# Loop peeling and revised wait thresholds in the expert-weight prefetch, the shared-expert down projection and the sorted-block pipeline

A Trainium2 kernel in raw Bass, reviewed for correctness before it was run.

## The reference

~~~python
import numpy as np
import jax
import jax.numpy as jnp
def _softmax(x, axis=-1):
    return jax.nn.softmax(x, axis=axis)
def _gelu(x):
    return jax.nn.gelu(x, approximate=True)
def _silu(x):
    return jax.nn.silu(x)
def _sigmoid(x):
    return jax.nn.sigmoid(x)
def _layernorm(x, axis=-1, eps=1e-05):
    m = jnp.mean(x, axis=axis, keepdims=True)
    v = jnp.var(x, axis=axis, keepdims=True)
    return (x - m) / jnp.sqrt(v + eps)
def _scatter_add(tgt, idx, src, axis=0):
    return tgt.at[idx].add(src)
def _segment_sum(src, seg, n):
    return jax.ops.segment_sum(src, seg, n)
kernel_name = 'mk_adaln_d1_jaxref_r4_f8030c'
def setup_inputs(seed: int=0):
    np.random.seed(seed)
    _w = jnp.asarray
    def _L0_attn_setup():
        import jax, jax.numpy as jnp
        import numpy as np
        BATCH, SEQ, D_MODEL, D_STATE = (4, 1024, 512, 256)
        key = jax.random.key(seed)
        kx, kb, kc = jax.random.split(key, 3)
        x = jax.random.normal(kx, (BATCH, SEQ, D_MODEL), dtype=jnp.float32)
        B = jax.random.normal(kb, (D_STATE, D_MODEL), dtype=jnp.float32) * 0.01
        C = jax.random.normal(kc, (D_MODEL, D_STATE), dtype=jnp.float32) * 0.01
        D = jnp.zeros((D_MODEL,), dtype=jnp.float32)
        return {'x': x, 'B': B, 'C': C, 'D': D}
    _L0_attn_in = _L0_attn_setup()
    def _L0_ffn_setup():
        import jax, jax.numpy as jnp
        import numpy as np
        E = 8
        K = 2
        DIM = 512
        INTER = 352
        N_SHARED = 2
        STD = 0.02
        key = jax.random.key(seed)
        ks = jax.random.split(key, 9)
        B, S = (2, 512)
        return {'x': jax.random.normal(ks[0], (B, S, DIM), dtype=jnp.float32), 'gate_w': jax.random.normal(ks[1], (E, DIM), dtype=jnp.float32) * STD, 'router_bias': jnp.zeros((E,), dtype=jnp.float32), 'W1': jax.random.normal(ks[2], (E, DIM, INTER), dtype=jnp.float32) * STD, 'W3': jax.random.normal(ks[3], (E, DIM, INTER), dtype=jnp.float32) * STD, 'W2': jax.random.normal(ks[4], (E, INTER, DIM), dtype=jnp.float32) * STD, 'sw1': jax.random.normal(ks[5], (N_SHARED * INTER, DIM), dtype=jnp.float32) * STD, 'sw3': jax.random.normal(ks[6], (N_SHARED * INTER, DIM), dtype=jnp.float32) * STD, 'sw2': jax.random.normal(ks[7], (DIM, N_SHARED * INTER), dtype=jnp.float32) * STD}
    _L0_ffn_in = _L0_ffn_setup()
    _L0_c = _w((lambda *s: np.random.randn(*s).astype(np.float32) * 0.05)(1, 512))
    _L0_wmod = _w((lambda *s: np.random.randn(*s).astype(np.float32) * 0.05)(512, 6 * 512) * 512 ** (-0.5))
    _d = {'L0_attn_x': _L0_attn_in['x'], 'L0_attn_B': _L0_attn_in['B'], 'L0_attn_C': _L0_attn_in['C'], 'L0_attn_D': _L0_attn_in['D'], 'L0_ffn_gate_w': _L0_ffn_in['gate_w'], 'L0_ffn_router_bias': _L0_ffn_in['router_bias'], 'L0_ffn_W1': _L0_ffn_in['W1'], 'L0_ffn_W3': _L0_ffn_in['W3'], 'L0_ffn_W2': _L0_ffn_in['W2'], 'L0_ffn_sw1': _L0_ffn_in['sw1'], 'L0_ffn_sw3': _L0_ffn_in['sw3'], 'L0_ffn_sw2': _L0_ffn_in['sw2'], 'L0_c': _L0_c, 'L0_wmod': _L0_wmod}
    _x0 = _d['L0_attn_x']
    _d['L0_attn_x'] = jax.random.normal(jax.random.fold_in(jax.random.key(seed), 1), (1, 2048, 512), dtype=_x0.dtype)
    del _x0
    return _d
def reference(L0_attn_x, L0_attn_B, L0_attn_C, L0_attn_D, L0_ffn_gate_w, L0_ffn_router_bias, L0_ffn_W1, L0_ffn_W3, L0_ffn_W2, L0_ffn_sw1, L0_ffn_sw3, L0_ffn_sw2, L0_c, L0_wmod):
    def _L0_attn_ref(x, B, C, D):
        import jax, jax.numpy as jnp
        import numpy as np
        BATCH, SEQ, D_MODEL, D_STATE = (4, 1024, 512, 256)
        state = jnp.tanh(jnp.einsum('bsd,nd->bsn', x, B))
        return jnp.einsum('bsn,dn->bsd', state, C) + D * x
    def _L0_ffn_ref(x, gate_w, router_bias, W1, W3, W2, sw1, sw3, sw2):
        import jax, jax.numpy as jnp
        import numpy as np
        E = 8
        K = 2
        DIM = 512
        INTER = 352
        N_SHARED = 2
        STD = 0.02
        B, S, D = x.shape
        X = x.reshape(-1, D)
        T = X.shape[0]
        logits = jnp.einsum('td,ed->te', X, gate_w)
        scores = jax.nn.sigmoid(logits)
        sel = scores + router_bias[None, :]
        _, idx = jax.lax.top_k(sel, K)
        w = jnp.take_along_axis(scores, idx, axis=1)
        w = w / jnp.clip(jnp.sum(w, axis=-1, keepdims=True), 1e-12)
        gate_full = jnp.zeros((T, E), dtype=w.dtype).at[jnp.arange(T)[:, None], idx].set(w)
        h1 = jnp.einsum('td,edh->eth', X, W1)
        h3 = jnp.einsum('td,edh->eth', X, W3)
        y = jnp.einsum('eth,ehd->etd', jax.nn.silu(h1) * h3, W2)
        out = jnp.einsum('etd,te->td', y, gate_full)
        shared = jnp.einsum('th,dh->td', jax.nn.silu(jnp.einsum('td,hd->th', X, sw1)) * jnp.einsum('td,hd->th', X, sw3), sw2)
        out = out + shared
        return out.reshape(B, S, D)
    x = L0_attn_x
    mod = (_silu(L0_c) @ L0_wmod).reshape(L0_c.shape[0], 6, 1, -1)
    sa, ca, ga, sb, cb, gb = (mod[:, 0], mod[:, 1], mod[:, 2], mod[:, 3], mod[:, 4], mod[:, 5])
    ga = (2 * (ga >= 0) - 1) * jnp.maximum(jnp.abs(ga), 0.25)
    gb = (2 * (gb >= 0) - 1) * jnp.maximum(jnp.abs(gb), 0.25)
    h = _layernorm(x, axis=-1) * (1 + ca) + sa
    x = x + ga * _L0_attn_ref(h, L0_attn_B, L0_attn_C, L0_attn_D)
    h = _layernorm(x, axis=-1) * (1 + cb) + sb
    x = x + gb * _L0_ffn_ref(h, L0_ffn_gate_w, L0_ffn_router_bias, L0_ffn_W1, L0_ffn_W3, L0_ffn_W2, L0_ffn_sw1, L0_ffn_sw3, L0_ffn_sw2)
    return x
_drawn_inputs = setup_inputs
def setup_inputs(seed=0):
    import zlib
    import numpy as np
    out = dict(_drawn_inputs(seed))
    spreads = {'L0_attn_D': (0.0, 0.325), 'L0_ffn_router_bias': (0.0, 0.8)}
    factors = {'L0_attn_B': 6.532,
     'L0_attn_C': 6.521,
     'L0_ffn_gate_w': 8.0,
     'L0_ffn_W1': 7.96,
     'L0_ffn_W3': 7.806,
     'L0_ffn_W2': 7.794,
     'L0_ffn_sw1': 3.999,
     'L0_ffn_sw3': 3.911,
     'L0_ffn_sw2': 3.904}
    for name, (base, spread) in spreads.items():
        noise = np.random.default_rng([zlib.crc32(name.encode()), seed]).standard_normal(out[name].shape)
        drawn = base * np.exp(spread * noise) if base else spread * noise
        out[name] = jnp.asarray(drawn.astype(out[name].dtype))
    for name, factor in factors.items():
        out[name] = (out[name] * factor).astype(out[name].dtype)
    return out
~~~

## The kernel before

This version passed the check below.

Parts that the change does not touch are left out, as marked.

~~~python
from contextlib import ExitStack
import concourse.bass as bass
from concourse import mybir
F32 = mybir.dt.float32
F32R = mybir.dt.float32r
BF16 = mybir.dt.bfloat16
I32 = mybir.dt.int32
U32 = mybir.dt.uint32
ALU = mybir.AluOpType
ACT = mybir.ActivationFunctionType
AX = mybir.AxisListType
P = 128
T, D, N, F, E = 2048, 512, 256, 352, 8
KD, KN = D // P, N // P
NT = T // P
NP = NT // 2
KF = -(-F // P)
FP = KF * P
UP = 2 * F
WSZ = KD * UP + KF * D
WDN = KD * UP
PIECES = [(0, WDN // 2), (WDN // 2, WDN), (WDN, WSZ)]
NW = len(PIECES)
SMAX = 2 * T // P + E
SMIN = 2 * T // P
R = T + P
PAD_ACT = 3
KR = 20
SHARED_A, SHARED_B = E + 1, E
EPS = 1e-5
BIG = 3.0e38
# ... lines 32 to 38 left out
CW = _at
TB_ROW, TB_OFF = 0, SMAX
TB_NEED = TB_OFF + SMAX + 1
TB_ORDER = TB_NEED + SMAX + 1
TB_FIN = TB_ORDER + E + 2
TB_N = TB_FIN + E + 2
TB_ITERS = TB_N + E
TB_JEND = TB_ITERS + 1
TB_PAR = TB_ITERS + 2
TBW = TB_PAR + E + 4
def build(nc, x, ccol, wmod, bt, ct, dvec, gwt, rb, w_all, consts, out):
    hs = nc.dram_tensor("hs_rows", (T, D), F32, kind="Internal").ap()
    xs = nc.dram_tensor("xs_rows", (E * R + P, D), F32, kind="Internal").ap()
    ys = nc.dram_tensor("ys_rows", (SMAX * P, D), F32, kind="Internal").ap()
    with ExitStack() as ctx:
        def sb(name, shape, dt=F32):
            return ctx.enter_context(nc.sbuf_tensor(name, shape, dt))
        def sem(name):
            return ctx.enter_context(nc.semaphore(name))
        bank = [ctx.enter_context(nc.psum_tensor(f"bank{i}", [P, 512], F32)) for i in range(8)]
# ... lines 59 to 99 left out
        rs2 = sb("rs2", [P, 2])
        sc = sb("sc", [P, NT, E])
        oh = [sb("oh1", [P, NT, E]), sb("oh2", [P, NT, E])]
        sel = sb("sel", [P, 2, E])
        ra = sb("ra", [P, 2, E])
# ... lines 105 to 109 left out
        idx4 = [sb(f"idx4{b}", [P, 4], U32) for b in range(2)]
        sw = sb("sw", [P, 2, NT])
        den = sb("den", [P, NT])
        wts = sb("wts", [P, NT, 2])
        pos = sb("pos", [P, NT, 2])
        nE = sb("nE", [P, E])
        idx = [[sb(f"idx{j}{k}", [P, 1], U32) for k in range(2)] for j in range(2)]
# ... lines 117 to 141 left out
        silb = [gbuf[:, k * P:(k + 1) * P] for k in range(KF)] + [big3[:, 0:P]]
        ring = [x_all[:, NT // 2 + r * KD:NT // 2 + (r + 1) * KD, :] for r in range(2)] + [
            raw[:, r * KD * D:(r + 1) * KD * D].rearrange("p (k n) -> p k n", k=KD) for r in range(2)]
        l_small = sem("l_small")
# ... lines 146 to 148 left out
        l_wm = [sem(f"l_wm{j}") for j in range(4)]
        l_w0 = [sem(f"l_w0{k}") for k in range(NW)]
        s_w0 = sem("s_w0")
        s_sil = sem("s_sil")
# ... lines 153 to 192 left out
        s_pad, s_pad_act = sem("s_pad"), sem("s_pad_act")
        w_hi, w_raw, w_ready = [sem(f"w_hi{k}") for k in range(NW)], sem("w_raw"), sem("w_ready")
        q = {}
        for sec in "ASC":
            for n in ("xt", "xhi", "xlo", "up", "silu", "g", "gt", "ghi", "glo", "dn", "y", "idx"):
                q[sec, n] = sem(f"{n}_{sec}")
            q[sec, "xin"] = [sem(f"xin{j}_{sec}") for j in range(2)]
            q[sec, "ydma"] = [sem(f"ydma{j}_{sec}") for j in range(2)]
        s_gath = [sem(f"s_gath{j}") for j in range(2)]
        s_c2, s_c3, s_c4 = sem("s_c2"), sem("s_c3"), sem("s_c4")
        block = ctx.enter_context(nc.Block())
        WM = [1, 0, 2, 4, 3, 5]
        def iterations(eng, body, first=0):
            for it in range(first, 4):
                body(it, it, it)
            with eng.Fori(4, NP) as it:
                body(it, 4, NP - 1)
            for it in range(NP, NP + 4):
                body(it, it, it)
        at = [0]
        def value(eng, v):
            if isinstance(v, int):
                return v
            at[0] += 1
            reg = eng.alloc_register(f"value{at[0]}")
            eng.reg_mov(reg, v)
            return reg
        def pairs_of_b(eng):
            return eng.value_load(ti[0:1, TB_ITERS:TB_ITERS + 1], min_val=NP - 2, max_val=SMAX // 2 - 2) + 2
        def is_last(lo):
            return int(lo == NP + 2)
        def live(lag, lo, hi):
            return lo - lag >= 0 and hi - lag < NP
        def pad(eng, first, end, done):
            eng.wait_ge(s_cnt, 1)
            for e in range(first, end):
                n = eng.value_load(ti[0:1, TB_N + e:TB_N + e + 1], min_val=0, max_val=T)
                eng.dma_start(xs[bass.ds(n + e * R, P), :], zrow[:, :]).then_inc(done, 16)
        def steps(eng, iters, step):
            for j in range(2):
                step(0, j, None, j == 0)
            with eng.Fori(1, iters) as i:
                for j in range(2):
                    step(i, j, None, False)
            for c in range(2):
                for j in range(2):
                    step(iters + c, j, c, False)
            with eng.Fori(2, NP - 1) as c:
                for j in range(2):
                    step(iters + c, j, c, False)
            for j in range(2):
                step(iters + (NP - 1), j, NP - 1, j == 1)
        @block.sync
        def _(sp):
            wm_v = wmod.rearrange("(k p) (j n) -> j p k n", p=P, j=6)
            x_v = x.rearrange("(g b p) d -> g p b d", b=4, p=P)
            def piece(i):
                if i >= 4:
                    sp.wait_ge(s_mod, i - 3)
                sp.dma_start(ring[i % 4], wm_v[WM[i]]).then_inc(l_wm[i % 4], 16)
            def tiles(g):
                sp.dma_start(x_all[:, 4 * g:4 * g + 4, :], x_v[g]).then_inc(l_x[g], 16)
            sp.dma_start(c_in[:, :], ccol).then_inc(l_small, 16)
            sp.dma_start(cst[:, :], consts).then_inc(l_small, 16)
            piece(0)
            piece(1)
            tiles(0)
            piece(2)
            sp.dma_start(btr, bt).then_inc(l_attn, 16)
            sp.dma_start(dbc, dvec.to_broadcast([P, D])).then_inc(l_attn, 16)
            sp.dma_start(cga[:, :, :], ct).then_inc(l_attn, 16)
            for i in range(3, 6):
                piece(i)
            sp.wait_ge(s_mod, 4)
            for k, (a, b) in enumerate(PIECES):
# ... lines 268 to 296 left out
            iterations(sp, body)
            def load(src, j, row):
                sp.dma_start(xin[:, j, :], src[bass.ds(row, P), :]).then_inc(q["S", "xin"][j], 16)
            pad(sp, 0, E - PAD_ACT, s_pad)
            sp.wait_ge(s_pad, 16 * (E - PAD_ACT + 2))
# ... lines 302 to 309 left out
            sp.wait_ge(s_tab, 1)
            iters = pairs_of_b(sp)
            def next_b(i, j):
                row = row_of(i * 2 + (j + 3))
                sp.wait_ge(q["S", "xt"], i * 2 + (j + 2))
                load(xs, 1 - j, row)
            def next_c(i, j, tile):
                sp.wait_ge(q["S", "xt"], i * 2 + (j + 2))
# ... lines 318 to 328 left out
            store_y(0, 0)
            with sp.Fori(1, iters - 2) as i:
                for j in range(2):
                    next_b(i, j)
                    store_y(i - 1 + j, 1 - j)
            next_b(iters - 2, 0)
            store_y(iters - 3, 1)
            for n in range(-3, 0):
                j = n % 2
                next_c(iters + (n - j) // 2, j, n + 3)
                store_y(iters + (n - j) // 2 - 1 + j, 1 - j)
            next_c(iters, 0, 3)
            store_y(iters - 1, 1)
            next_c(iters, 1, 4)
            store_out(0, 0)
            with sp.Fori(1, NP - 2) as c:
                for j in range(2):
                    next_c(iters + c, j, c * 2 + (j + 3))
                    store_out(c - 1 + j, 1 - j)
            next_c(iters + (NP - 2), 0, NT - 1)
            store_out(NP - 3, 1)
            for c in (NP - 2, NP - 1):
# ... lines 351 to 355 left out
        def _(pool):
# ... lines 357 to 359 left out
            pool.wait_ge(pchain, 3)
            def fetch(row, off, slot_free):
                pool.dma_start(raw[:, :], w_all[bass.ds(row * P, P), :]).then_inc(w_raw, 16)
                slot_free()
                for k, (a, b) in enumerate(PIECES):
                    pool.dma_start(whi[:, bass.ds(off + a, b - a)], w_all[bass.ds(row * P, P), a:b],
                                   max_dma_last_dim=8192).then_inc(w_hi[k], 16)
            def low(n, off, pieces=range(NW)):
                raw_there, hi_there = value(pool, n * 16), value(pool, n * 16)
                for k in pieces:
# ... lines 370 to 373 left out
                    pool.wait_ge(w_hi[k], hi_there)
                    pool.tensor_tensor(wlo[:, bass.ds(off + a, b - a)], raw[:, a:b],
                                       whi[:, bass.ds(off + a, b - a)].bitcast(F32), ALU.subtract).then_inc(w_ready, 1)
            def with_d(it, lo, hi):
                if live(1, lo, hi):
# ... lines 379 to 390 left out
            def body(it, lo, hi):
# ... lines 392 to 410 left out
                if lo == hi == 3:
                    pool.wait_ge(w_ready, NW)
                    fetch(0, WSZ, lambda: None)
                def scatter():
                    p = it - 3
# ... lines 416 to 419 left out
                    for j in range(2):
                        for k in range(2):
                            pool.indirect_dma_start(
                                xs[:, :], bass.IndirectOffsetOnAxis(ap=idx4[is_last(lo)][:, 2 * j + k:2 * j + k + 1],
                                                              axis=0),
                                hrow[is_last(lo)][:, j, :], None).then_inc(s_scat, 16)
                def add_shared(p, j):
                    pool.wait_ge(q["A", "y"], p * 2 + (j + 1))
                    xt = x_all[:, bass.ds(p * 2 + j, 1), :].rearrange("p a d -> p (a d)")
                    pool.tensor_tensor(xt, xt, fbuf, ALU.add).then_inc(s_fa, 1)
                if live(4, lo, hi):
                    add_shared(it - 4, 1)
                if live(3, lo, hi) and is_last(lo):
                    scatter()
                if live(3, lo, hi):
                    add_shared(it - 3, 0)
                if live(3, lo, hi) and not is_last(lo):
                    scatter()
                if lo in (NP, NP + 1):
                    low(1, WSZ, [[0, 1], [2]][lo - NP])
            body(0, 0, 0)
            pool.wait_ge(s_ga, 1)
            pool.wait_ge(l_attn, 48)
            for n in range(KN):
                pool.tensor_tensor(cga[:, n, :], cga[:, n, :], mods[:, 2, :], ALU.mult).then_inc(s_cga, 1)
            pool.tensor_tensor(a12[:, 0, :], dbc, mods[:, 2, :], ALU.mult).then_inc(s_a12, 1)
            pool.wait_ge(s_a12, 1)
            pool.tensor_tensor(a12[:, 1, :], a12[:, 0, :], mods[:, 0, :], ALU.mult).then_inc(s_a12, 1)
            pool.wait_ge(s_a12, 2)
            pool.tensor_tensor(a12[:, 0, :], a12[:, 0, :], mods[:, 1, :], ALU.mult).then_inc(s_a12, 1)
            pool.wait_ge(s_a12, 3)
            iterations(pool, body, 1)
            def table(at, low_, high_):
                return pool.value_load(ti[0:1, bass.ds(at, 1)], min_val=low_, max_val=high_)
            pool.wait_ge(s_tab, 1)
            for j in range(2):
                pool.wait_ge(q["S", "xin"][j], 16)
            jend = table(TB_JEND, 3, E + 2)
            with pool.Fori(2, jend) as n:
                row = table(n + (TB_ORDER - 1), 0, E)
                fin = table(n + (TB_FIN - 2), 0, SMAX)
                off = table(n + (TB_PAR), 0, WSZ)
                pool.wait_ge(w_ready, n * NW)
                fetch(row, off, lambda: (pool.wait_ge(q["A", "dn"], NT), pool.wait_ge(q["S", "dn"], fin)))
                low(n, off)
            iters = pairs_of_b(pool)
            stored = value(pool, iters * 16)
            pool.wait_ge(s_tab, 1)
            for j in range(2):
                pool.wait_ge(q["S", "ydma"][j], stored)
            def gather(i, j, first):
                known, used = value(pool, i * 4 + (2 * j + 2)), None if first else value(pool, i * 2 + (j - 1))
                pool.wait_ge(s_tab, 1)
                pool.wait_ge(q["C", "idx"], known)
                if not first:
                    pool.wait_ge(s_c2, used)
                for k, dst in ((0, tbuf), (1, xtf)):
                    pool.indirect_dma_start(dst[:, j, :], None, ys[:, :],
                                            bass.IndirectOffsetOnAxis(ap=idx[j][k][:, :], axis=0)
                                            ).then_inc(s_gath[j], 16)
            for j in range(2):
                gather(0, j, True)
            with pool.Fori(1, NP) as i:
                for j in range(2):
                    gather(i, j, False)
        @block.scalar
        def _(act):
            def hidden(p, j, lo):
                n = p * 2 + (j + 1)
                act.wait_ge(q["A", "up"], n)
                if lo > 3 or j:
                    act.wait_ge(q["A", "g"], p * 2 + j)
                act.activation(s1[:, :], bank[2][:, 0:F], ACT.Silu).then_inc(q["A", "silu"], 1)
                act.wait_ge(q["A", "gt"], n)
                if lo > 3 or j:
                    act.wait_ge(q["A", "dn"], p * 2 + j)
                act.activation(gth[:, :], bank[4 + j][:, 0:FP], ACT.Copy).then_inc(q["A", "ghi"], 1)
            def first_weights(k):
# ... lines 498 to 567 left out
            def result(i, j, first):
                act.wait_ge(q["S", "dn"], i * 2 + (j + 1))
                if not first:
                    act.wait_ge(q["S", "ydma"][j], i * 16)
                act.activation(ybuf[:, j, :], bank[5 + j][:, :], ACT.Copy).then_inc(q["S", "y"], 1)
            def step(i, j, c, end):
                first = isinstance(i, int) and end
                if first or not end:
                    if not first:
                        act.wait_ge(q["S", "up"], i * 2 + j)
                    high(i + j, 1 - j)
                act.wait_ge(q["S", "up"], i * 2 + (j + 1))
                if not first:
                    act.wait_ge(q["S", "g"], i * 2 + j)
                act.activation(s1[:, :], bank[2][:, 0:F], ACT.Silu).then_inc(q["S", "silu"], 1)
                act.wait_ge(q["S", "gt"], i * 2 + (j + 1))
                if not first:
                    act.wait_ge(q["S", "dn"], i * 2 + j)
                act.activation(gth[:, :], bank[4][:, 0:FP], ACT.Copy).then_inc(q["S", "ghi"], 1)
                if (c is None or isinstance(c, int) and c + j == 0) and not first:
                    result(i - 1 + j, 1 - j, isinstance(i, int) and i <= 1 - j)
            act.wait_ge(s_stp, NP)
            act.wait_ge(s_tab, 1)
            iters = pairs_of_b(act)
            high(0, 0)
            steps(act, iters, step)
        @block.tensor
        def _(pe):
# ... lines 596 to 626 left out
            def transposes(dst, src):
                for k in range(KD):
                    mm = pe.transpose(dst[:, k * P:(k + 1) * P], src[:, k * P:(k + 1) * P], ident)
                return mm
            def up(sec, i, j, off, there=None):
                xh, xl = (xah, xal) if sec == "A" else (xbh, xbl)
                pe.wait_ge(q[sec, "xlo"], i * 2 + (j + 1))
                for m in range(KD):
                    a = slice(m * P, (m + 1) * P)
                    if there and m % (KD // 2) == 0:
                        pe.wait_ge(w_ready, there[m // (KD // 2)])
                    for h in range(2):
                        w = off + (m * UP + h * F)
                        wh, wl = whi[:, bass.ds(w, F)], wlo[:, bass.ds(w, F)]
                        dst = bank[2 + h][:, 0:F]
# ... lines 642 to 644 left out
                mm.then_inc(q[sec, "up"], 1)
            def down(sec, i, j, off, to, there=None):
                pe.wait_ge(q[sec, "glo"], i * 2 + (j + 1))
                if there:
                    pe.wait_ge(w_ready, there)
                for m in range(KF):
                    a = slice(m * P, (m + 1) * P)
                    w = off + (WDN + m * D)
                    wh, wl = whi[:, bass.ds(w, D)], wlo[:, bass.ds(w, D)]
                    dst = bank[to + j][:, :]
                    pe.matmul(dst, gth[:, a], wh, start=(m == 0), stop=False)
                    pe.matmul(dst, gth[:, a], wl, start=False, stop=False)
                    mm = pe.matmul(dst, gtl[:, a], wh, start=False, stop=(m == KF - 1))
                mm.then_inc(q[sec, "dn"], 1)
            def turn_g(dst):
                for m in range(KF):
                    mm = pe.transpose(dst[:, m * P:(m + 1) * P], gbuf[:, m * P:(m + 1) * P], ident)
                return mm
            def body(it, lo, hi):
                if live(1, lo, hi):
                    p = it - 1
                    pe.wait_ge(s_t, p * 2 + 2)
                    if lo > 1:
                        pe.wait_ge(s_tlo, p * 2)
                    if lo > 3:
                        pe.wait_ge(q["A", "g"], (it - 4) * 2 + 2)
                    for j in range(2):
                        mm = transposes(bank[2 + j], tbuf[:, j, :])
                    mm.then_inc(s_tT, 1)
                if live(3, lo, hi):
                    p = it - 3
                    pe.wait_ge(s_h2, p * 2 + 2)
                    if lo > 3:
                        pe.wait_ge(q["A", "glo"], p * 2)
                    for j in range(2):
                        mm = transposes(bank[4 + j], h2[:, j, :])
                    mm.then_inc(s_h2T, 1)
                if live(2, lo, hi):
                    p = it - 2
                    pe.wait_ge(s_slo, p + 1)
                    if lo > 2:
                        pe.wait_ge(s_x1, p * 2)
                    if lo == 3:
                        pe.wait_ge(s_modc, 6)
                    if lo > 3:
                        pe.wait_ge(q["A", "y"], (it - 4) * 2 + 1)
                    for j in range(2):
                        t = slice(j * P, (j + 1) * P)
                        mm = product(bank[j][:, :], [(shi[:, n, t], slo[:, n, t], chi[:, n, :], clo[:, n, :])
                                                     for n in range(KN)])
                    mm.then_inc(s_at, 1)
                def last_tile():
                    if lo > 4 or hi > lo:
                        pe.wait_ge(q["A", "y"], (it - 4) * 2)
                    down("A", it - 4, 1, 0, 0)
                if is_last(lo):
                    last_tile()
                if live(3, lo, hi):
                    p = it - 3
                    pe.wait_ge(s_xtf, p * 2 + 2)
                    if lo > 3:
                        pe.wait_ge(s_sc, p)
                        pe.wait_ge(s_rt, (it - 4) * KR + 15)
                    for j in range(2):
                        for k in range(KD):
                            mm = pe.matmul(bank[7][:, j * E:(j + 1) * E], xtf[:, j, k * P:(k + 1) * P],
                                           gw[:, k, :], start=(k == 0), stop=(k == KD - 1))
                    mm.then_inc(s_gate, 1)
                    if lo == hi == 3:
                        pe.wait_ge(w_ready, NW)
                if live(3, lo, hi):
                    if live(1, lo, hi):
                        pe.wait_ge(s_tlo, (it - 1) * 2 + 2)
                    if lo > 3:
                        pe.wait_ge(q["A", "g"], (it - 3) * 2)
                    up("A", it - 3, 0, 0)
                if live(2, lo, hi):
                    pe.wait_ge(s_x1, (it - 2) * 2 + 2)
                if live(4, lo, hi) and not is_last(lo):
                    last_tile()
                def ranks():
                    pe.wait_ge(s_rt, (it - 3) * KR + 13)
                    at_, all_ = 2 * E, 4 * E
                    pe.matmul(bank[7][:, at_:at_ + 2 * E], tri_b[:, :], mask[:, :, :], start=True, stop=False)
                    pe.matmul(bank[7][:, at_ + E:at_ + 2 * E], ones_b[:, :], mask[:, 0, :], start=False, stop=True)
                    pe.matmul(bank[7][:, all_:all_ + E], ones_b[:, :], mask[:, 0, :], start=True, stop=False)
                    pe.matmul(bank[7][:, all_:all_ + E], ones_b[:, :], mask[:, 1, :],
                              start=False, stop=True).then_inc(s_rank, 1)
                if is_last(lo):
                    ranks()
                if live(3, lo, hi):
                    pe.wait_ge(s_xtf, (it - 3) * 2 + 2)
                    pe.wait_ge(q["A", "g"], (it - 3) * 2 + 1)
                    turn_g(bank[4]).then_inc(q["A", "gt"], 1)
                if live(1, lo, hi):
                    p = it - 1
                    pe.wait_ge(s_thi, p * 2 + 2)
                    pe.wait_ge(s_tlo, p * 2 + 2)
                    if lo > 1:
                        pe.wait_ge(s_tanh, p * 2)
                    for n in range(KN):
                        t = slice(n * P, (n + 1) * P)
                        mm = product(bank[6][:, n * 2 * P:(n + 1) * 2 * P],
                                     [(bhi[:, k, t], blo[:, k, t], thi[:, k, :], tlo[:, k, :]) for k in range(KD)])
                    mm.then_inc(s_stp, 1)
                if live(3, lo, hi):
                    up("A", it - 3, 1, 0)
                    if not is_last(lo):
                        ranks()
                if live(3, lo, hi):
                    p = it - 3
                    if lo > 3:
                        pe.wait_ge(q["A", "y"], (it - 4) * 2 + 1)
                    down("A", p, 0, 0, 0)
                    pe.wait_ge(q["A", "g"], p * 2 + 2)
                    turn_g(bank[5]).then_inc(q["A", "gt"], 1)
            pe.wait_ge(s_fold, 1)
            body(1, 1, 1)
            modulation(4)
            pe.wait_ge(s_foldc, 1)
            pe.wait_ge(s_modc, 5)
            pe.wait_ge(l_gate, 32)
            body(2, 2, 2)
            pe.wait_ge(s_x1, 2)
            modulation(5)
            iterations(pe, body, 3)
            def turn(i, j):
                pe.wait_ge(q["S", "xin"][j], i * 16 + 16)
                transposes(bank[j], xin[:, j, :]).then_inc(q["S", "xt"], 1)
            off_b = [pe.alloc_register(f"off_b{j}") for j in range(2)]
            need_up = [pe.alloc_register(f"need_up{k}") for k in range(2)]
            need_dn = [pe.alloc_register(f"need_dn{j}") for j in range(2)]
            def look_up(n, j):
                pe.reg_mov(off_b[j], pe.value_load(ti[0:1, bass.ds(n + TB_OFF, 1)], min_val=0, max_val=WSZ))
                need = pe.value_load(ti[0:1, bass.ds(n + TB_NEED, 1)], min_val=NW, max_val=NW * (E + 1))
                for k in range(2):
                    pe.reg_mov(need_up[k], need + (k + 1))
                pe.reg_mov(need_dn[j], need + NW)
            def step(i, j, c, end):
                first, last = isinstance(i, int) and end, not isinstance(i, int) and end
                off = pe.snap(off_b[j], min_val=0, max_val=WSZ)
                if not last:
                    if not first:
                        pe.wait_ge(q["S", "xlo"], i * 2 + j)
                    turn(i + j, 1 - j)
                if not first:
                    pe.wait_ge(q["S", "g"], i * 2 + j)
                up("S", i, j, off, need_up)
                if not first:
                    off = pe.snap(off_b[1 - j], min_val=0, max_val=WSZ)
                    if c is None or isinstance(c, int) and 2 * c + j <= 2:
                        if not (isinstance(i, int) and i <= 1):
                            pe.wait_ge(q["S", "y"], i * 2 + (j - 2))
                    else:
                        pe.wait_ge(q["C", "y"], c * 2 + (j - 2))
                    down("S", i - 1 + j, 1 - j, off, 5, need_dn[1 - j])
                if c is None:
                    look_up(i * 2 + (j + 1), 1 - j)
                elif isinstance(c, int) and c + j == 0:
                    pe.reg_mov(off_b[1], off_b[0])
                    pe.reg_mov(need_dn[1], need_dn[0])
                pe.wait_ge(q["S", "g"], i * 2 + (j + 1))
                turn_g(bank[4]).then_inc(q["S", "gt"], 1)
            pe.wait_ge(s_tab, 1)
            iters = pairs_of_b(pe)
            pe.wait_ge(q["A", "y"], NT)
            pe.wait_ge(q["A", "glo"], NT)
            pe.wait_ge(s_tlo, NT)
            pe.wait_ge(s_tanh, NT)
            turn(0, 0)
            look_up(0, 0)
            steps(pe, iters, step)
            pe.wait_ge(q["C", "y"], NT - 2)
            down("S", iters + (NP - 1), 1, pe.snap(off_b[1], min_val=0, max_val=WSZ), 5)
        @block.vector
        def _(dve):
            count = [0]
            def link(ins, wait=True):
                count[0] += 1
                ins.then_inc(chain, 1)
                if wait:
                    dve.wait_ge(chain, count[0])
            dve.wait_ge(l_small, 32)
            link(dve.tensor_copy(tri_b[:, :], const("tri")))
            link(dve.tensor_copy(ones_b[:, :], const("ones")))
            dve.wait_ge(s_sil, 1)
            for k in range(KD):
                dve.tensor_scalar(silb[k], const("ones"), sil[:, k:k + 1], None, ALU.mult).then_inc(s_silb, 1)
            def guard(m, t, done):
                g, t1, t2 = mods[:, m, :], t[:, 0, :], t[:, 1, :]
                link(dve.tensor_scalar(t1, g, 0.0, 2.0, ALU.is_ge, ALU.mult))
                link(dve.scalar_tensor_tensor(t2, g, -1.0, g, ALU.mult, ALU.max))
                link(dve.tensor_scalar(t2, t2, 0.25, None, ALU.max))
                dve.scalar_tensor_tensor(g, t1, -1.0, t2, ALU.add, ALU.mult).then_inc(done, 1)
            io, io8 = (const(n).rearrange("p (t e) -> p t e", e=E) for n in ("io", "io8"))
            def product_a(p, j, lo):
                n = p * 2 + (j + 1)
                dve.wait_ge(q["A", "silu"], n)
                if lo > 3 or j:
                    dve.wait_ge(q["A", "gt"], p * 2 + j)
                dve.tensor_tensor(gbuf[:, 0:F], s1[:, :], bank[3][:, 0:F], ALU.mult).then_inc(q["A", "g"], 1)
            def low_a(p, j, lo):
# ... lines 847 to 849 left out
            def finish_a(p, j, lo):
                dve.wait_ge(q["A", "dn"], p * 2 + (j + 1))
                if lo > 3 or j:
                    dve.wait_ge(s_fa, p * 2 + j)
                dve.tensor_tensor(fbuf, bank[j][:, :], mods[:, 5, :], ALU.mult).then_inc(q["A", "y"], 1)
            def route(it, lo, hi, *which):
                if not live(3, lo, hi):
                    return
                p = it - 3
# ... lines 859 to 861 left out
                for n in which:
# ... lines 863 to 893 left out
                    if n == 19:
                        if lo > 3 and not is_last(lo):
                            dve.wait_ge(s_scat, p * 64)
                        rows_of_pair = idx4[is_last(lo)][:, :].rearrange("p (t k) -> p t k", k=2)
                        ins = dve.tensor_scalar(rows_of_pair, pos[:, pair, :], 0.0, None, ALU.add)
                    ins.then_inc(s_rt, 1)
            r0 = slice(0, 1)
            S, J = SMAX, E + 2
# ... lines 902 to 915 left out
            def table_rows():
                dve.wait_ge(s_rt, NP * KR)
                link(dve.tensor_tensor(nE[:, :], rbase[:, :], const("eoff"), ALU.subtract))
                b3 = big3[:, 0:E * NT].rearrange("p (e t) -> p e t", e=E)
                link(dve.tensor_tensor(b3, nE[:, :].unsqueeze(2).to_broadcast([P, E, NT]),
                                       const("thr").unsqueeze(1).to_broadcast([P, E, NT]), ALU.is_gt), False)
                dve.tensor_copy(ti[:, TB_N:TB_N + E], nE[r0, :]).then_inc(s_cnt, 1)
                dve.wait_ge(chain, count[0])
                link(dve.tensor_reduce(tl[:, :], b3, AX.X, ALU.add))
                link(dve.tensor_scalar(ne[:, :], tl0, 1.0, None, ALU.min), False)
                link(dve.tensor_tensor_scan(cum[:, :], const("ones")[:, 0:E], tl[:, :], 0.0, ALU.mult, ALU.add), False)
                link(dve.tensor_scalar(rmt[:, :], tl0, -float(P), float(R), ALU.mult, ALU.add))
# ... lines 928 to 937 left out
            def table_rest():
                link(dve.tensor_scalar(tqi[:, :], tq[:, :], 1.0, None, ALU.add), False)
                link(dve.tensor_scalar(ti[:, TB_NEED:TB_NEED + S], tq[:, 0:S], float(NW), float(NW),
                                       ALU.mult, ALU.add), False)
                link(dve.tensor_scalar(ti[:, TB_NEED + S:TB_NEED + S + 1], last_n, float(NW), float(NW),
                                       ALU.mult, ALU.add), False)
                link(dve.tensor_scalar(ev[:, :], const("even")[r0, :], total, None, ALU.is_lt))
                link(dve.tensor_scalar(tqi[:, :], tqi[:, :], 1, None, ALU.bitwise_and), False)
                link(dve.tensor_reduce(tr[:, 0:1], ev[:, :], AX.X, ALU.add), False)
                link(dve.tensor_tensor(done, over(ordn, J), per(const("jseq")[r0, :], J), ALU.is_lt), False)
                link(dve.tensor_tensor(used, over(ordn, J), per(const("jseq0")[r0, :], J), ALU.is_le))
                link(dve.tensor_scalar(ti[:, TB_OFF:TB_OFF + S + 1], tqi[:, :], float(WSZ), None, ALU.mult), False)
                link(dve.tensor_scalar(ti[:, TB_ITERS:TB_ITERS + 1], tr[:, 0:1], -2.0, None, ALU.add), False)
                link(dve.tensor_scalar(ti[:, TB_JEND:TB_JEND + 1], last_n, 2.0, None, ALU.add), False)
# ... lines 952 to 956 left out
            def first_weights(k):
                a, b = PIECES[k]
                dve.wait_ge(s_w0, k + 1)
                dve.tensor_tensor(wlo[:, a:b], raw[:, a:b], whi[:, a:b].bitcast(F32),
                                  ALU.subtract).then_inc(w_ready, 1)
            def body(it, lo, hi):
                def between(*which):
# ... lines 964 to 1092 left out
            for k in range(KD):
                dve.tensor_scalar(bhi[:, k, :], btr[:, k, :], cols[:, 1, k:k + 1], None, ALU.mult).then_inc(s_bhi, 1)
            for k in range(KD):
                dve.wait_ge(s_bhi, k + 1)
# ... lines 1097 to 1150 left out
            def finish(i, c, j):
                dve.wait_ge(q["S", "dn"], i * 2 + (j + 1))
                xt = x_all[:, bass.ds(c * 2 + j, 1), :].rearrange("p a d -> p (a d)")
                y, n = ybuf[:, j, :], c * 2 + (j + 1)
                dve.wait_ge(s_gath[j], c * 32 + 32)
                if isinstance(c, int) and c == 0:
                    dve.wait_ge(q["S", "ydma"][j], iters * 16)
                else:
                    dve.wait_ge(q["C", "ydma"][j], c * 16)
# ... lines 1160 to 1167 left out
                dve.tensor_tensor(y, y, xt, ALU.add).then_inc(s_c4, 1)
            def step(i, j, c, end):
                first, last = isinstance(i, int) and end, not isinstance(i, int) and end
                if not last:
# ... lines 1172 to 1176 left out
                if not first:
                    dve.wait_ge(q["S", "gt"], i * 2 + j)
                dve.tensor_tensor(gbuf[:, 0:F], s1[:, :], bank[3][:, 0:F], ALU.mult).then_inc(q["S", "g"], 1)
                dve.wait_ge(q["S", "ghi"], i * 2 + (j + 1))
                if not first:
                    dve.wait_ge(q["S", "dn"], i * 2 + j)
                dve.tensor_tensor(gtl[:, :], bank[4][:, 0:FP], gth[:, :].bitcast(F32),
                                  ALU.subtract).then_inc(q["S", "glo"], 1)
# ... lines 1185 to 1193 left out
            for j in range(2):
                offsets(0, j, True)
            dve.wait_ge(s_fa, NT)
            steps(dve, iters, step)
            finish(iters + (NP - 1), NP - 1, 1)
def kernel(L0_attn_x, L0_attn_B, L0_attn_C, L0_attn_D, L0_ffn_gate_w, L0_ffn_router_bias, L0_ffn_W1,
# ... lines 1200 to 1224 left out
    put("io", np.tile(np.arange(E), 2))
    put("io8", np.tile(np.arange(E) + E, 2))
# ... lines 1227 to 1247 left out
    args = [nc.dram_tensor(k, a.shape, mybir.dt.from_np(a.dtype), kind="ExternalInput").ap()
            for k, a in arrays.items()]
    res = nc.dram_tensor("out", (T, D), F32, kind="ExternalOutput").ap()
# ... lines 1251 to 1254 left out
~~~

## The change

The first two trips of the sorted-block pipeline are unrolled, so that first uses of a buffer need no wait on a count of zero. The first in-loop weight fetch, which follows the shared expert, is likewise peeled. Later fetches free their weight slot on the transpose of the following block, which the tensor engine issues after the last down projection that reads the slot. In the first phase, one wait before the second tile's down projection now covers both output banks, and the separate wait for bank 0 is removed.

~~~diff
--- before.py
+++ after.py
@@ -228,11 +228,12 @@
             for e in range(first, end):
                 n = eng.value_load(ti[0:1, TB_N + e:TB_N + e + 1], min_val=0, max_val=T)
                 eng.dma_start(xs[bass.ds(n + e * R, P), :], zrow[:, :]).then_inc(done, 16)
         def steps(eng, iters, step):
-            for j in range(2):
-                step(0, j, None, j == 0)
-            with eng.Fori(1, iters) as i:
+            for i in range(2):
+                for j in range(2):
+                    step(i, j, None, i + j == 0)
+            with eng.Fori(2, iters) as i:
                 for j in range(2):
                     step(i, j, None, False)
             for c in range(2):
                 for j in range(2):
@@ -454,14 +455,17 @@
             pool.wait_ge(s_tab, 1)
             for j in range(2):
                 pool.wait_ge(q["S", "xin"][j], 16)
             jend = table(TB_JEND, 3, E + 2)
-            with pool.Fori(2, jend) as n:
+            pool.wait_ge(w_ready, 2 * NW)
+            fetch(table(TB_ORDER + 1, 0, E), 0, lambda: pool.wait_ge(q["A", "dn"], NT))
+            low(2, 0)
+            with pool.Fori(3, jend) as n:
                 row = table(n + (TB_ORDER - 1), 0, E)
                 fin = table(n + (TB_FIN - 2), 0, SMAX)
                 off = table(n + (TB_PAR), 0, WSZ)
                 pool.wait_ge(w_ready, n * NW)
-                fetch(row, off, lambda: (pool.wait_ge(q["A", "dn"], NT), pool.wait_ge(q["S", "dn"], fin)))
+                fetch(row, off, lambda: pool.wait_ge(q["S", "gt"], fin + 1))
                 low(n, off)
             iters = pairs_of_b(pool)
             stored = value(pool, iters * 16)
             pool.wait_ge(s_tab, 1)
@@ -693,10 +697,9 @@
                         mm = product(bank[j][:, :], [(shi[:, n, t], slo[:, n, t], chi[:, n, :], clo[:, n, :])
                                                      for n in range(KN)])
                     mm.then_inc(s_at, 1)
                 def last_tile():
-                    if lo > 4 or hi > lo:
-                        pe.wait_ge(q["A", "y"], (it - 4) * 2)
+                    pe.wait_ge(q["A", "y"], (it - 4) * 2 + 1)
                     down("A", it - 4, 1, 0, 0)
                 if is_last(lo):
                     last_tile()
                 if live(3, lo, hi):
@@ -752,10 +755,8 @@
                     if not is_last(lo):
                         ranks()
                 if live(3, lo, hi):
                     p = it - 3
-                    if lo > 3:
-                        pe.wait_ge(q["A", "y"], (it - 4) * 2 + 1)
                     down("A", p, 0, 0, 0)
                     pe.wait_ge(q["A", "g"], p * 2 + 2)
                     turn_g(bank[5]).then_inc(q["A", "gt"], 1)
             pe.wait_ge(s_fold, 1)
@@ -792,9 +793,9 @@
                 up("S", i, j, off, need_up)
                 if not first:
                     off = pe.snap(off_b[1 - j], min_val=0, max_val=WSZ)
                     if c is None or isinstance(c, int) and 2 * c + j <= 2:
-                        if not (isinstance(i, int) and i <= 1):
+                        if not isinstance(i, int) or i * 2 + j > 2:
                             pe.wait_ge(q["S", "y"], i * 2 + (j - 2))
                     else:
                         pe.wait_ge(q["C", "y"], c * 2 + (j - 2))
                     down("S", i - 1 + j, 1 - j, off, 5, need_dn[1 - j])
~~~

## The check

The check is the build for the chip, then a run in the instruction-level simulator with its race detector on. The run must end, and the outputs must be finite and agree with the reference within bounds. The ways it can end:

A. it passes
B. a data race: two accesses to the same memory (SBUF, PSUM or DRAM) that nothing orders, a PSUM bank conflict among them
C. a semaphore race: a wait that different increments can meet, or an increment or clear that is not ordered with a wait and can change what the wait sees
D. deadlock or hang: instructions wait on each other for ever, whether the build finds the cycle, the simulator stops, or the run times out
E. NaN or inf turns up in an output or on the way
F. wrong values: finite, but they differ from the reference by more than the check allows
G. a read of memory that was never written or still holds another tile's data, or an access out of bounds
H. the build refuses the kernel: no space, an operand or instruction that the hardware rules do not allow, or a check of the builder such as low-precision accumulation
I. the chip stops the program with an error

## The review, before the run

**Weight slot reuse (`whi`, `wlo`): the place deserving the least trust.** Order 0 sits at offset 0, order 1 at `WSZ`, and order n reuses the slot of order n-2.
- The old gate was `q["S","dn"] >= fin`. The new gate is `pool.wait_ge(q["S", "gt"], fin + 1)`.
- For block b, PE issues `up(b)`, `down(b-1)`, then `turn_g(bank[4]).then_inc(q["S","gt"], 1)`. Count fin+1 is the transpose of block fin, which follows `down(fin-1)`, the slot's last reader.
- Matmuls start and complete in program order (the Trainium skill, "TensorE: Matmul & The Clock Gate"). The kernel already relies on this wherever a group increments only on its last `mm`.

**Could that gate deadlock?**
- Block fin is the first block of order n-1. It needs `w_ready` up to n·NW, and Pool has itself waited for `w_ready >= n * NW` before the fetch.
- Block fin always exists. For the last order (shared B), fin ends order last-2, so block fin belongs to the last routed expert.
- If order 1 had no blocks, fin is 0 at n=3. The wait is then for block 0, whose weights come from the peeled fetch.
- One doubt is that `FIN[n-2]` is computed in omitted lines. If it counted through order n-1, the gate would need weights not yet fetched. Double buffering and the old n=2 case point to `FIN[0] = 0`.

**Peeled fetch n=2.**
- `TB_ORDER + 1` equals n + (TB_ORDER - 1), and offset 0 is the even-order slot.
- `low(2, 0)` awaits 32 on the raw-load count; one fetch preceded it. `w_ready` goes from 2·NW to 3·NW, which is what n=3 waits for.
- `q["A","dn"] >= NT` still protects slot 0. Slot `WSZ` never served phase A, so later trips may drop that wait.
- Top-2 routing leaves at least two experts occupied, so `jend >= 4` and `Fori(3, jend)` has a trip.

**Banks 0 and 1 in phase A.**
- - `last_tile` writes bank 1, whose previous `finish_a` reader is counted by y = 2(it-4). Waiting for 2(it-4)+1 is stricter.
- `down("A", p, 0, ...)` writes bank 0 and needs y >= 2(it-4)+1. For every trip with lo > 3 where tile 0 is live, `last_tile` ran earlier in the same PE body: by `is_last` at NP+2, by `live(4)` otherwise. The removed wait is covered.
- For it=4 to NP+1 the attention product already waits for this value earlier in the body, so nothing new blocks.
- - At NP+2 the wait is for `finish_a(NP-2, 0)`, whose down projection was issued in PE body NP+1. Pool's order, `add_shared(it - 3, 0)` within body `it`, suggests Vector finishes it there too. Those Vector lines are omitted, so a small deadlock chance remains.
- At NP+3, `finish_a(NP-1, 0)` needs only the preceding down and `add_shared(NP-2, 1)`.

**Banks 5 and 6 in phase S.**
- `step(i, j)` writes block b = 2i+j-1; the bank was last used by b-2, so y >= 2i+j-2 is needed.
- The new test `i * 2 + j > 2` skips (0,1) and (1,0), which are first uses. It waits for 1 at (1,1). The old `i <= 1` would have skipped (1,1) once i=1 became an integer, so the update is needed and right.

**Other effects of integer i=1.**
- - Among the steps with integer i, `end` is true only at (0,0), so `first` is unchanged.
- Scalar's `result(0, 1, True)` drops only a wait for zero. `result(1, 0, False)` waits for `ydma[0] >= 16`.
- Trips total 2 + (iters-2) + NP, as before, with iters at least 8. The tensor, scalar and vector engines share `steps`; sync keeps its own matching loop.
- PE's `snap`, `look_up` and rewritten registers were already used back to back in one loop body, so straight-line use is no new case. Extra register pressure is a small build risk.

**Numerics, shapes and dtypes** are untouched. Semaphore `gt` is incremented only by PE, once per block, so no other increment can meet the wait.

Chances: A 86%, B 4%, C 1%, D 5%, E 0%, F 1%, G 1%, H 2%, I 0%.

Forecast: A.

## The result

The version passed the check.

## Which parts matter

Each of these was run through the same check:

- the change without its part at lines 458 to 458 (from `with pool.Fori(2, jend) as n:`) of the kernel before: passed the check
- the change without its part at lines 463 to 463 (from `fetch(row, off, lambda: (pool.wait_ge(q["A", "dn"], NT), pool.wait_ge(`) of the kernel before: passed the check
- the change without its part at lines 697 to 698 (from `if lo > 4 or hi > lo:`) of the kernel before: passed the check

## Why

**Weight slots.** The tensor engine's `step` for block b issues `up("S", i, j, off, need_up)`, then the down projection of block b-1, then `turn_g(bank[4]).then_inc(q["S", "gt"], 1)`. A `gt` count of fin+1 is therefore the transpose of block fin, issued after the down projection of block fin-1. If fin counts the blocks through order n-2, that is the last reader of the slot that fetch n overwrites. The Trainium skill page "TensorE: Matmul & The Clock Gate" says matmuls start and complete in program order, so this later increment covers the earlier reads.

The run that kept the old fetch line in the loop also passed. Its gate, `q["S","dn"] >= fin`, is met earlier, so the two gates are interchangeable for this check. The margin of the new one is narrow on both sides (neither slip was run):
- Waiting for `fin` would be met before the down projection of block fin-1 is issued, so a DMA could overwrite weights still to be read.
- Waiting for `fin + 2` could need a block of order n itself, whose weights are not yet fetched.

**Peeled fetch.** `low(2, 0)` waits for 32 on the raw and high loads. One earlier fetch gave 16 and the peeled one gives the rest. `w_ready` then rises from 2·NW to 3·NW, which is the first wait of `pool.Fori(3, jend)`.

The run that kept `with pool.Fori(2, jend) as n:` passed too, so with these inputs the peel is not needed. If the first table entry is 0, trip n=2 then waits for the transpose of block 0, which the tensor engine issues after all phase-A down projections. That also covers the dropped `q["A", "dn"]` wait. The peel matters if order 1 has no blocks. Block 0 would then need the weights that the unpeeled fetch holds back until block 0 is transposed (not run).

**Banks 0 and 1 in phase A.** NP is 8, and the trips are 0 to 3, the loop 4 to 7, then 8 to 11. On trips 4 to 9 the attention product already waits for `(it - 4) * 2 + 1` earlier in the same body, so both the removed wait and the stricter one repeat it. Only trips 10 and 11 differ.
- On trip 10, `last_tile` now waits for 13, ahead of the down projection into bank 0. The removed wait asked for the same 13.
- On trip 11 the wait is 15, and the shown code writes bank 1 only, for which 14 is enough.

The run that kept the looser condition in `last_tile` passed, with the other wait still removed. On trip 10 it asks only for 12, yet bank 0's last reader has count 13. Something else must therefore order that read for the check. `down("A", 7, 0, ...)` waits for a `glo` count of 15 from the Vector engine, and Vector's own order would close the gap if `finish_a(6, 0)` precedes that increment. The lines that would show it are left out.

**Banks 5 and 6 in phase S.** Steps (0,1) and (1,0) write blocks 0 and 1, the phase's first uses of banks 5 and 6. Step (1,1) writes block 2 into bank 5, and `i * 2 + j > 2` lets its wait for y >= 1 through. Keeping the old test beside the peeled i=1 would have dropped that wait. An indirect order may remain, since Scalar evacuates block 0 before the silu of block 2. That version was not run.

**Not settled.** The computation of `TB_FIN`, the Vector order in phase A, and other routings are not shown.

## On a chip

The runs shown used the simulator only, with no sign of a run on a chip. The slot gate rests on in-order matmul completion, which the tensor engine skill page states. The PSUM skill page says a bank collision on the chip raises an error and can give wrong data, so the stricter wait in `last_tile`, which orders bank 0 directly on trip 10, should not be loosened before the left-out Vector lines have been read.

## The review in hindsight

The forecast was right. The deciding step was listing the tensor engine's order within a block, up, previous down, transpose, and reading count fin+1 against it. It also checked that block fin can run on weights already fetched, which closes the deadlock side if fin counts the blocks through order n-2.

One account was incomplete and one statement was stronger than the evidence. "The removed wait is covered" is right, since the stricter wait in `last_tile` suffices. The run without it passed too, so for this check the order on trip 10 has another source as well. The review did not look at the `glo` wait inside `down`, which is printed and is the natural candidate.

"So the update is needed and right" for step (1,1) shows only that a direct wait would be lost. Scalar's `result(0, 0)` comes before the silu of block 2, and the tensor engine waits for a `g` count of 3 before its second use of bank 5 in that phase. Whether the wait is strictly needed was not run.

The small deadlock chance left at NP+2 was fair, given the omitted Vector lines.

## What to carry to other kernels

When a buffer's release moves to a different semaphore, write out the engine's issue order, confirm that the engine also completes in that order, and find which count first follows the last reader. Then check that the producer of that count does not need the data being held back. When a wait is removed, evaluate the remaining waits trip by trip, since the steady loop may repeat a bound that only the final trips lack. A version that passes with a wait left out shows that the wait was not needed for that check, but not which other order replaces it.
